# A change to a kernel

A Trainium2 kernel in raw Bass. Each change is traced through the code before it is run; then its result is given, and at the end why.

## The inputs

From the reference program:

~~~python
kernel_name = 'mk_seq_postln_d4_jaxref_r8_fd84b2'
~~~

The reference program's inputs, by name, type and shape:

~~~text
L0_attn_x: float32 [8, 256, 128]
L0_attn_phazor: float32 [128, 2]
L0_attn_phazor_init: float32 [128, 2]
L0_attn_last_conv_re: float32 [128]
L0_attn_last_conv_im: float32 [128]
L0_ffn_router_w: float32 [8, 128]
L0_ffn_w_gate: float32 [8, 256, 128]
L0_ffn_w_up: float32 [8, 256, 128]
L0_ffn_w_down: float32 [8, 128, 256]
L1_attn_wq: float32 [128, 128]
L1_attn_wk: float32 [128, 128]
L1_attn_wv: float32 [128, 128]
L1_attn_wo: float32 [128, 128]
L1_ffn_g1: float32 [128]
L1_ffn_g2: float32 [128]
L1_ffn_Wq: float32 [128, 128]
L1_ffn_Wkc: float32 [32, 128]
L1_ffn_Wvc: float32 [32, 128]
L1_ffn_Wo: float32 [128, 128]
L1_ffn_Wr: float32 [8, 128]
L1_ffn_expert_bias: float32 [8]
L1_ffn_sW1: float32 [128, 128]
L1_ffn_sW2: float32 [128, 128]
L1_ffn_sW3: float32 [128, 128]
L1_ffn_eW1: float32 [8, 128, 128]
L1_ffn_eW2: float32 [8, 128, 128]
L1_ffn_eW3: float32 [8, 128, 128]
L2_attn_Wq: float32 [128, 128]
L2_attn_bq: float32 [128]
L2_attn_Wk: float32 [128, 128]
L2_attn_bk: float32 [128]
L2_attn_Wv: float32 [128, 128]
L2_attn_bv: float32 [128]
L2_attn_Wo: float32 [128, 128]
L2_attn_bo: float32 [128]
L2_ffn_integration_weight: float32 [128]
L2_ffn_mu: float32 [128]
L2_ffn_router_w1: float32 [128, 32]
L2_ffn_router_b1: float32 [32]
L2_ffn_router_w2: float32 [32, 8]
L2_ffn_router_b2: float32 [8]
L2_ffn_halt_w1: float32 [128, 32]
L2_ffn_halt_b1: float32 [32]
L2_ffn_halt_w2: float32 [32, 1]
L2_ffn_halt_b2: float32 [1]
L2_ffn_expert_w1: float32 [8, 256, 64]
L2_ffn_expert_b1: float32 [8, 64]
L2_ffn_expert_w2: float32 [8, 64, 384]
L2_ffn_expert_b2: float32 [8, 384]
L2_ffn_shared_w1: float32 [256, 64]
L2_ffn_shared_b1: float32 [64]
L2_ffn_shared_w2: float32 [64, 384]
L2_ffn_shared_b2: float32 [384]
L2_ffn_shared_weight: float32 []
L2_ffn_refine_w1: float32 [128, 256]
L2_ffn_refine_b1: float32 [256]
L2_ffn_refine_w2: float32 [256, 128]
L2_ffn_refine_b2: float32 [128]
L3_attn_q_w: float32 [128, 128]
L3_attn_q_b: float32 [128]
L3_attn_k_w: float32 [128, 128]
L3_attn_k_b: float32 [128]
L3_attn_v_w: float32 [128, 128]
L3_attn_v_b: float32 [128]
L3_attn_pk_w: float32 [128, 128]
L3_attn_pk_b: float32 [128]
L3_attn_pv_w: float32 [128, 128]
L3_attn_pv_b: float32 [128]
L3_ffn_centroid: float32 [8, 128]
L3_ffn_Wg: float32 [8, 128, 342]
L3_ffn_bg: float32 [8, 342]
L3_ffn_W1: float32 [8, 128, 342]
L3_ffn_b1: float32 [8, 342]
L3_ffn_W2: float32 [8, 342, 128]
L3_ffn_b2: float32 [8, 128]
~~~

## The kernel

This version passes the check below. Parts that the changes do not touch are left out, as marked.

~~~python
from contextlib import ExitStack
import concourse.bass as bass
from concourse import mybir
ALU = mybir.AluOpType
ACT = mybir.ActivationFunctionType
F32 = mybir.dt.float32
BF16 = mybir.dt.bfloat16
U32 = mybir.dt.uint32
AX_X = mybir.AxisListType.X
D = 128
SEQ = 256
BATCH = 8
CHUNKS = 2
PER_CHUNK = 2
PASSES = BATCH // (CHUNKS * PER_CHUNK)
TOK = SEQ * PER_CHUNK
TILES = TOK // 128
# ... lines 18 to 25 left out
RING_H, RING_S = 8, 3
# ... lines 27 to 38 left out
W_DYN = dict(ro_w1=32, ro_w2=8, ha_w1=32, ha_w2=128, ex_w1=1024, ex_w2=1536, sh_w1=128, sh_w2=384,
# ... lines 40 to 48 left out
    def at(self, *event):
        return self.order[event]
def spread(ap, axis, n):
    dims = [list(x) for x in ap.ap]
    return bass.AP(ap.tensor, ap.offset, dims[:axis] + [[0, n]] + dims[axis:])
def build(nc, x_in, packs, out):
    with ExitStack() as ctx:
        def sb(name, shape, dt=F32):
            return ctx.enter_context(nc.sbuf_tensor(name, shape, dt))
# ... lines 58 to 62 left out
        CH = range(CHUNKS)
        B2 = range(PER_CHUNK)
# ... lines 65 to 67 left out
        def part(pack, name):
            at = 0
            for n, width in PACKS[pack].items():
                if n == name:
                    return w[pack][:, at:at + width]
                at += width
            raise KeyError(name)
        ident = part("const", "ident")
# ... lines 76 to 78 left out
        hid = sb("hid", [128, RING_H, TOK])
# ... lines 80 to 87 left out
        stats = sb("stats", [128, TILES, 6])
        mv = sb("mv", [128, TILES, 2])
        rstd = sb("rstd", [128, TILES])
        expo = sb("expo", [128, 3, 4])
        small = sb("small", [128, 14, 64])
# ... lines 93 to 101 stand in the diff
        def slot(i):
            return work[:, i, :]
# ... lines 104 to 116 left out
        filled = ctx.enter_context(nc.semaphore("psum_filled"))
# ... lines 118 to 139 left out
        resid = signal("resid", [(s, c) for s in ("C", "D1", "E", "F", "G") for c in CH])
        roped = signal("roped", [(c, n) for c in CH for n in ("q", "qs", "k", "ks")])
        rope_sum = signal("rope_sum", [(c, n) for c in CH for n in ("q", "k")])
        v_ready = signal("v_ready", [(s, c) for s in ("C", "D1") for c in CH])
        lat_qk = signal("lat_qk", [(c, n) for c in CH for n in ("q", "k")])
        units = [("C", c, u) for c in CH for u in range(4)] + [("D1", c, u) for c in CH for u in range(8)]
        masked = signal("masked", [u for u in units if u[0] == "C"])
        maxed = signal("maxed", units)
        probs = signal("probs", units)
        probs_t = signal("probs_t", units)
        attended = signal("attended", units)
        att_t = signal("att_t", [(s, c) for s in ("C", "D1") for c in CH])
        loc_qk = signal("loc_qk", [(c, n) for c in CH for n in ("q", "k")])
        loc_v = signal("loc_v", [(c, b) for c in CH for b in B2])
        lunits = [(c, b, j) for c in CH for b in B2 for j in range(4)]
        loc_masked = signal("loc_masked", lunits)
        loc_max = signal("loc_max", lunits)
        loc_shift = signal("loc_shift", lunits)
        loc_exp = signal("loc_exp", lunits)
        loc_inv = signal("loc_inv", lunits)
        loc_p = signal("loc_p", lunits)
        loc_pt = signal("loc_pt", lunits)
        loc_own = signal("loc_own", [(c, b, h) for c in CH for b in B2 for h in range(2)])
        loc_out = signal("loc_out", [(c, b, h) for c in CH for b in B2 for h in range(2)])
# ... lines 164 to 193 left out
        def bank(*key):
            return ps[fills[key] % BANKS]
        def full(*key):
            return fills[key] + 1
# ... lines 198 to 201 left out
        def tiles(ap):
            return ap.rearrange("p (t d) -> p t d", t=TILES)
        FFN = {
            "B": (8, 2, 128, "ffn0"),
            "D2": (9, 1, 128, "ffn1"),
# ... lines 207 to 213 stand in the diff
            return 8 + 5 * c
        def a_k(c):
            return 9 + 5 * c
        def a_v(c):
            return 10 + 5 * c
        def a_o(c):
# ... lines 220 to 226 stand in the diff
        def slot_weight(c, k):
# ... lines 228 to 242 left out
        def _(pe):
            readers = []
            def begin(key, *drained_by):
                n = len(readers)
                if n >= BANKS:
                    for s, e in readers[n - BANKS]:
                        pe.wait_ge(s.s, s.at(*e))
                fills[key] = n
                readers.append(drained_by)
                return ps[n % BANKS]
            def turned(key, src, *drained_by):
                bk = begin(key, *drained_by)
                for t in range(TILES):
                    last = nc.tensor.transpose(bk[:, t * 128:(t + 1) * 128], src(t), ident)
                last.then_inc(filled, 1)
            def chunk_turned(s, c, norm, src):
                pe.wait_ge(normed.s, normed.at(norm, c))
                turned((s, c, "xt"), lambda t: src[:, c, t, :], (xt_ready, (s, c)))
            def whole(key, lhsT, rhs, rows, *drained_by):
                bk = begin(key, *drained_by)
                nc.tensor.matmul(seqs(bk[0:rows, :]) if len(rhs.shape) == 3 else bk[0:rows, :], lhsT, rhs,
                                 start=True, stop=True).then_inc(filled, 1)
            def by_token(key, lhsT, rhs, cols, *drained_by):
                bk = begin(key, *drained_by)
# ... lines 267 to 271 left out
            def experts(s, c):
                n_e, nf, rows, pack = FFN[s]
# ... lines 274 to 286 left out
                pe.wait_ge(landed[pack], 16)
                for e in range(n_e):
                    for f in range(nf):
                        j = e * nf + f
                        whole((s, c, "gate", j), gate[:, j * rows:(j + 1) * rows], xtv(c), rows,
                              (silu, (s, c, j)))
                        whole((s, c, "up", j), up[:, j * rows:(j + 1) * rows], xtv(c), rows,
                              (hidden, (s, c, j)))
# ... lines 295 to 307 stand in the diff
                    if s == "C":
                        nc.tensor.matmul(bk[:, 0:128], q[r, b * 256:b * 256 + 128],
                                         k[r, b * 256:b * 256 + 128], start=True, stop=True)
                        last = nc.tensor.matmul(bk[:, 128:384], q[r, b * 256 + 128:b * 256 + 256],
                                                k[r, b * 256:b * 256 + 256], start=True, stop=True)
                    else:
                        for i in range(2):
                            last = nc.tensor.matmul(bk[:, i * 256:(i + 1) * 256],
# ... lines 316 to 332 stand in the diff
                    pe.wait_ge(probs_t.s, probs_t.at(s, c, u))
                    blocks = [(0, 0), (1, 0), (1, 1)] if s == "C" else [(0, 0), (0, 1), (1, 0), (1, 1)]
                    for i, (qt, key) in enumerate(blocks):
                        first = i == 0 or blocks[i - 1][0] != qt
                        end = i == len(blocks) - 1 or blocks[i + 1][0] != qt
# ... lines 338 to 369 stand in the diff
                    bk = begin(("E", c, "v", b), (loc_v, (c, b)))
                    for i in range(4):
                        for h in range(2):
                            last = nc.tensor.matmul(bk[64 * h:64 * h + 64, i * 128:(i + 1) * 128],
# ... lines 374 to 395 stand in the diff
                    for half in range(2):
                        bk = begin(("E", c, "av", b, half), (loc_own, (c, b, half)))
                        r = slice(64 * half, 64 * half + 64)
                        for j in range(4):
# ... lines 400 to 421 stand in the diff
                pe.wait_ge(ro_hid.s, ro_hid.at(c))
# ... lines 423 to 425 left out
                bk = begin(("F", c, "oht"), (oh_t, (c,)))
# ... lines 427 to 435 left out
            def dynamics_step(n, c):
# ... lines 437 to 439 left out
                for h in HN:
                    bk = begin(("F", n, c, h), (gelu, (n, c, h)))
                    rows = 32 if h == "halt" else 64 if h == "sh" else 128
# ... lines 443 to 493 left out
            def look_back(c):
# ... lines 495 to 502 left out
                by_token(("G", c, "v"), xt_tile(c), part(wt, "v"), 128, (look_v, (c, "v")))
# ... lines 504 to 527 left out
                av = look_e(c)
# ... lines 529 to 550 left out
            with pe.Fori(0, PASSES) as p:
# ... lines 552 to 563 left out
                for c in CH:
                    chunk_turned("C", c, "b", x)
                    pe.wait_ge(xt_ready.s, xt_ready.at("C", c))
                    pe.wait_ge(landed["att1"], 16)
# ... lines 568 to 581 stand in the diff
                    by_token(("D2", c, "logits"), xt_tile(c), part("lat", "router"), E8, (logits, ("D2", c)))
                    experts("D2", c)
                for c in CH:
# ... lines 585 to 591 stand in the diff
                    pe.wait_ge(landed["dyn"], 16)
# ... lines 593 to 622 left out
        def _(dve):
# ... lines 624 to 631 left out
            def step(ins):
                after(mark(ins))
# ... lines 634 to 644 left out
            dve.wait_ge(landed["cols"], 16)
# ... lines 646 to 688 left out
            def norm(n, c, src):
                for t in range(TILES):
                    last = V.bn_stats(stats[:, t, :], src(t))
                step(last)
                for t in range(TILES):
                    last = V.bn_aggr(mv[:, t, :], stats[:, t, :])
                last.then_inc(power_in.s, 1)
                dve.wait_ge(power_in.s, power_in.at(n, c))
                dve.wait_ge(power_out.s, power_out.at(n, c))
                for t in range(TILES):
                    last = V.tensor_scalar(x[:, c, t, :], src(t), mv[:, t, 0:1], rstd[:, t:t + 1],
                                           ALU.subtract, ALU.mult)
                last.then_inc(normed.s, 1)
                dve.wait_ge(normed.s, normed.at(n, c))
# ... lines 703 to 780 left out
                step(V.tensor_tensor(lg, lg, spread(part("rows", "e_bias"), 1, TILES), ALU.add))
# ... lines 782 to 817 left out
            def experts(s, c, router):
                n_e, nf, rows, pack = FFN[s]
# ... lines 820 to 835 left out
                for e in range(n_e):
# ... lines 837 to 851 left out
                    if e >= 1:
# ... lines 853 to 871 stand in the diff
                        V.tensor_reduce(nm[:, 0:1], sm[:, 0:128], AX_X, ALU.max, negate=True)
                        V.tensor_reduce(nm[:, 1:2], sm[:, 128:384], AX_X, ALU.max,
                                        negate=True).then_inc(maxed.s, 1)
                    else:
# ... lines 876 to 896 stand in the diff
                dve.wait_ge(resid.s, resid.at(s, c))
                if bias is not None:
# ... lines 899 to 927 stand in the diff
                        v = own.rearrange("p (i h q) -> p i h q", i=4, h=4)
                        V.tensor_tensor(v, bank("E", c, "av", b, half).rearrange("p (i h q) -> p i h q", i=4, h=4),
                                        spread(spread(part("const", "own_head"), 1, 4), 3, 32),
                                        ALU.mult).then_inc(loc_own.s, 1)
                        dve.wait_ge(loc_own.s, loc_own.at(c, b, half))
# ... lines 933 to 945 stand in the diff
                softmax_in("F", c, lg)
                top = top2(softmax_out("F", c))
                step(V.tensor_tensor(small1(S_M), top[:, :, 0], top[:, :, 1], ALU.add))
                step(V.reciprocal(small1(S_A), small1(S_M)))
# ... lines 950 to 1001 left out
            def look_back(c):
                prod = seqs(slot(G_PROD))
                for name, dst, bias, rows in (("v", tiles(slot(G_V)), "v_b", 128), ("vp", tiles(slot(G_VPREV))[0:32], "v_b", 32),
                                              ("pv", tiles(slot(G_PV)), "pv_b", 128)):
                    dve.wait_ge(filled, full("G", c, name))
                    V.tensor_tensor(dst, tiles(bank("G", c, name)[0:rows, :]),
                                    spread(part("rows", bias)[0:rows, :], 1, TILES), ALU.add).then_inc(look_v.s, 1)
# ... lines 1009 to 1028 left out
                V.tensor_scalar(small1(S_P), bank("G", c, "dot")[:, 0:TILES], scale, None,
                                ALU.mult).then_inc(look_dot.s, 1)
# ... lines 1031 to 1056 left out
                dve.wait_ge(filled, full("G", c, "av"))
                for t in range(TILES):
                    last = V.scalar_tensor_tensor(x[:, c, t, :], bank("G", c, "av")[:, t * 128:(t + 1) * 128],
                                                  small1(S_M)[:, t:t + 1], x[:, c, t, :], ALU.mult, ALU.add)
                last.then_inc(resid.s, 1)
                dve.wait_ge(resid.s, resid.at("G", c))
            with dve.Fori(0, PASSES) as p:
# ... lines 1064 to 1090 left out
                for c in CH:
                    q, k = seqs(slot(a_q(c))), seqs(slot(a_k(c)))
                    for name, dst, tab in (("q", slot(a_q(c)), "ropeC"), ("qs", slot(A_T1), "ropeS"),
                                           ("k", slot(a_k(c)), "ropeC"), ("ks", slot(A_T2), "ropeS")):
                        dve.wait_ge(filled, full("C", c, name))
                        if c == 1 and name in ("qs", "ks"):
# ... lines 1097 to 1108 stand in the diff
                    dve.wait_ge(resid.s, resid.at("D1", c))
                    rms("d2", c, lambda t: y[:, t, :])
                    step(V.tensor_tensor(x[:, c], x[:, c], y, ALU.add))
                for c in CH:
                    latent_router_a(c)
# ... lines 1114 to 1121 stand in the diff
                    if i == 0:
                        dynamics_pick(*nc_)
# ... lines 1124 to 1127 left out
                for c in CH:
                    dve.wait_ge(filled, full("F", c, "zt"))
                    V.scalar_tensor_tensor(x[:, c], x[:, c], 2.0, tiles(bank("F", c, "zt")[:]), ALU.mult,
                                           ALU.add).then_inc(resid.s, 1)
                    dve.wait_ge(resid.s, resid.at("F", c))
# ... lines 1133 to 1136 left out
                for c in CH:
# ... lines 1138 to 1140 left out
                    V.tensor_tensor(x[:, c], tiles(bank("H", c, "b2")[:]), x[:, c], ALU.add).then_inc(b2_in.s, 1)
# ... lines 1142 to 1145 left out
        def _(act):
            A = nc.scalar
            count = [0]
            def step(ins):
                ins.then_inc(act_step, 1)
                count[0] += 1
                act.wait_ge(act_step, count[0])
# ... lines 1153 to 1161 left out
            def turned(s, c, gain=None):
                act.wait_ge(filled, full(s, c, "xt"))
                src = seqs(bank(s, c, "xt")[:])
                if gain is None:
                    A.activation(xtv(c), src, ACT.Copy).then_inc(xt_ready.s, 1)
                else:
                    A.activation(xtv(c), src, ACT.Copy, scale=gain).then_inc(xt_ready.s, 1)
            def small_exp(s, c, cols):
                act.wait_ge(exp_in.s, exp_in.at(s, c))
                A.activation(small[:, 11, 0:cols], small[:, 10, 0:cols], ACT.Exp).then_inc(exp_out.s, 1)
            def experts(s, c, routers):
                n_e, nf, rows, pack = FFN[s]
                for j in range(n_e * nf):
# ... lines 1175 to 1177 left out
                    src, dst = bank(s, c, "gate", j)[0:rows, :], gate_act[0:rows, j % RING_S, :]
                    if s == "H":
                        A.activation(dst, src, ACT.Silu, bias=col("bg", j, rows)).then_inc(silu.s, 1)
                    else:
# ... lines 1182 to 1223 stand in the diff
                for h in range(4):
                    last = A.activation(q4[:, :, h, :], src, ACT.Identity, bias=cc(C_BQM + h),
                                        scale=part("const", "head_rows")[:, h:h + 1])
                last.then_inc(loc_qk.s, 1)
# ... lines 1228 to 1244 stand in the diff
                             bias=col("ro_b1", 0, 32)).then_inc(ro_hid.s, 1)
                small_exp("F", c, TILES * E8)
                act.wait_ge(filled, full("F", c, "oht"))
                A.copy(oht(c), seqs(bank("F", c, "oht")[0:32, :]))
                A.copy(ohb[:, c, :], bank("F", c, "oht")[0:32, :]).then_inc(oh_t.s, 1)
                for k in range(2):
                    act.wait_ge(filled, full("F", c, "wb", k))
                    A.activation(slot_weight(c, k), bank("F", c, "wb", k)[:], ACT.Copy,
                                 scale=cc(C_OMSW)).then_inc(slot_w.s, 1)
            def dynamics_hidden(n, c):
# ... lines 1255 to 1258 left out
                for h in HN:
                    act.wait_ge(filled, full("F", n, c, h))
                    rows, dst, bias = {"halt": (32, F_HALT, col("ha_b1", 0, 32)),
# ... lines 1262 to 1288 left out
            def refine(c):
# ... lines 1290 to 1294 left out
                A.activation(slot(F_REF + 3 * c + 2), bank("F", c, "refined")[:], ACT.Identity, bias=cc(C_RB2),
                             scale=col("iw")).then_inc(ref_out.s, 1)
            def look_back(c):
# ... lines 1298 to 1303 left out
                A.copy(pht[:, c, :, 1:1 + SEQ], seqs(bank("G", c, "ph")[:])).then_inc(look.s, 1)
# ... lines 1305 to 1312 left out
                A.activation(small[:, 11, 0:TILES], small[:, 10, 0:TILES], ACT.Exp).then_inc(look_exp.s, 1)
                act.wait_ge(filled, full("G", c, "own"))
                A.copy(slot(G_AT), bank("G", c, "own")[:]).then_inc(look_at.s, 1)
                act.wait_ge(filled, full("G", c, "prev"))
                A.copy(slot(G_APREV)[0:32, :], bank("G", c, "prev")[0:32, :]).then_inc(look_at.s, 1)
            with act.Fori(0, PASSES) as p:
                act.wait_ge(input_landed, 16 * CHUNKS * p + 16 * CHUNKS)
                act.sem_inc(pass_begun, 1)
                for c in CH:
                    turned("B", c)
                    experts("B", c, {1: ("B", 64)})
                for c in CH:
# ... lines 1325 to 1331 stand in the diff
                        act.wait_ge(filled, full("D1", c, name))
# ... lines 1333 to 1345 stand in the diff
                for i, nc_ in enumerate(its):
# ... lines 1347 to 1357 left out
                for c in CH:
                    turned("H", c)
                    experts("H", c, {2: ("H", 4)})
                    act.wait_ge(filled, full("H", c, "wt"))
                    A.copy(slot(H_WT + c)[0:E8, :], bank("H", c, "wt")[0:E8, :]).then_inc(we_t.s, 1)
                act.sem_inc(pass_done, 1)
        @block.gpsimd
        def _(pool):
            G = nc.gpsimd
# ... lines 1367 to 1377 left out
            def step(ins):
                ins.then_inc(pool_step, 1)
                count[0] += 1
                pool.wait_ge(pool_step, count[0])
            def power(n, c):
# ... lines 1383 to 1390 left out
                    step(G.tensor_scalar(rstd[:], rstd[:], RMS_EPS, 1.0, ALU.add, ALU.mult))
# ... lines 1392 to 1397 stand in the diff
                for c in CH:
                    G.tensor_tensor(seqs(slot(8 * c + 1)), xtv(c), spread(inject[:, 1, :], 1, 2),
# ... lines 1400 to 1402 left out
                    G.tensor_tensor(gr, gr, spread(turn[:, 0, 0:256], 1, 2), ALU.mult).then_inc(conv_cos.s, 1)
# ... lines 1404 to 1406 left out
                for c in CH:
# ... lines 1408 to 1429 stand in the diff
                        power(n, c)
                for c in CH:
# ... lines 1432 to 1435 left out
        def _(sp):
# ... lines 1437 to 1495 left out
    def f(name):
        return np.asarray(i[name])
# ... lines 1498 to 1509 left out
    cols = dict(
        ph_re=column(ph[:, 0]), ph_im=column(ph[:, 1]), pi_re=column(pi[:, 0]), pi_im=column(pi[:, 1]),
        lc_re=column(f("L0_attn_last_conv_re")), lc_im=column(f("L0_attn_last_conv_im")),
        g1=column(f("L1_ffn_g1")), g2=column(f("L1_ffn_g2")), bq=column(f("L2_attn_bq")),
        bk=column(f("L2_attn_bk")), q_b=column(f("L3_attn_q_b")), k_b=column(f("L3_attn_k_b")),
        pk_b=column(f("L3_attn_pk_b")), mu=column(f(g + "mu")), iw=column(f(g + "integration_weight")),
# ... lines 1516 to 1520 left out
    rows = dict(bv=across(f("L2_attn_bv")), bo=across(f("L2_attn_bo")), e_bias=across(f("L1_ffn_expert_bias")),
                ro_b2=across(f(g + "router_b2")), v_b=across(f("L3_attn_v_b")), pv_b=across(f("L3_attn_pv_b")),
                centroid=f("L3_ffn_centroid").T)
# ... lines 1524 to 1535 left out
    att2 = dict(q=f("L2_attn_Wq"), k=f("L2_attn_Wk"), v=f("L2_attn_Wv"), o=f("L2_attn_Wo"))
# ... lines 1537 to 1553 left out
    return dict(cols=cols, const=const, stage=const, rows=rows, ffn0=ffn0, att1=att1, lat=lat, ffn1=ffn1, att2=att2,
                dyn=dyn, att3=att3, ffn3=ffn3)
# ... lines 1556 to 1564 left out
    for pack, parts in pack_inputs(inputs).items():
# ... lines 1566 to 1574 left out
~~~

## The check

Each version is built for the chip and then run in the instruction-level simulator with its race detector on. The run must end, and the outputs must be finite and agree with the reference within bounds. A version can fail by a data race, a semaphore race, a deadlock, NaN or inf, wrong values, a read of memory that it has not written, or a refusal by the build. The simulator fills memory that was never written with NaN and refuses most reads of bytes that still belong to an earlier tile. The race detector takes semaphore waits and drains, with what follows from them, as order. Queue order serves between TensorE's matmuls and transposes, except in the row-tile case below; on another engine it does not order a compute instruction's write after an earlier compute instruction's read, whatever the distance. It also counts as data races, when nothing orders them, two engines on one PSUM bank and 32-partition quadrant, reads included; two matmuls from different row tiles of one tiling mode into one bank and quadrant; and two Pool instructions in which different Q7 cores both read or both write the same 16 partitions, the cores being counted from each operand's start partition. A wait on an engine's compute instruction covers its earlier compute instructions. Most reads of SBUF or PSUM bytes last written under another tensor's name are refused, padding included.

## Change 1, to the kernel above

~~~diff
--- before.py
+++ after.py
@@ -93,9 +93,9 @@
         idx = sb("idx", [128, TILES, E8], U32)
         oh = sb("oh", [128, TILES, 4, E8])
         dense = sb("dense", [128, CHUNKS, TILES, E8])
-        rowsum = sb("rowsum", [128, 4, 2])
-        negmax = sb("negmax", [128, 4, 2])
-        lsm = sb("lsm", [128, 4, 2, 8])
+        rowsum = sb("rowsum", [128, 8, 2])
+        negmax = sb("negmax", [128, 8, 2])
+        lsm = sb("lsm", [128, 8, 2, 8])
         ohb = sb("ohb", [32, CHUNKS, TOK], BF16)
         slot_b = sb("slot_b", [32, 8 * 128], BF16)
         ps = [ctx.enter_context(nc.psum_tensor(f"bank{i}", [128, TOK], F32)) for i in range(BANKS)]
@@ -207,7 +207,7 @@
             "H": (8, 3, M3, "ffn3"),
         }
         ATT = {"C": (2, 64, "att1"), "D1": (4, 32, "lat")}
-        A_S, A_P, A_PT = (0, 1), (2, 3), (4, 5)
+        A_S, A_P, A_PT = (0, 1, 20), (2, 3, 21), (4, 5, 22)
         A_T1, A_T2 = 6, 7
         A_Y = 18
         def a_q(c):
@@ -220,7 +220,10 @@
             return 11 + 5 * c
         def a_ot(c):
             return 12 + 5 * c
-        L_S, L_PT, L_Q, L_V, L_O, L_OWN = 0, 4, 8, 16, 20, 22
+        L_S, L_Q, L_V, L_O, L_OWN = 0, 8, 16, 20, 22
+        batches = [(c, b) for c in CH for b in B2]
+        def local_slot(c, b, j):
+            return lunits.index((c, b, j)) % 8
         def local_q(c):
             return work[:, L_Q + 4 * c:L_Q + 4 * c + 4, :].rearrange("p s (n q) -> p (s n) q", q=128)
         F_EX, F_SH, F_HALT, F_CTRL, F_VEL, F_HS, F_XM, F_REF = 2, 6, 7, 8, 20, 22, 23, 2
@@ -295,13 +298,18 @@
                     if e >= 1:
                         down_product(e - 1)
                 down_product(n_e - 1)
-            def attention(s, c):
+            def attention(s):
                 heads, hd, pack = ATT[s]
-                q, k, v, o = (slot(f(c)) for f in (a_q, a_k, a_v, a_o))
-                vt = v[:, 0:TILES * heads * hd // (4 if s == "D1" else 1)].rearrange("p (t d) -> p t d", t=TILES)
-                n_u = PER_CHUNK * heads
-                def scores(u):
+                todo = [u[1:] for u in units if u[0] == s]
+                def scores(c, u):
                     b, h = divmod(u, heads)
+                    q, k = slot(a_q(c)), slot(a_k(c))
+                    if u == 0:
+                        pe.wait_ge(v_ready.s, v_ready.at(s, c))
+                        if s == "C":
+                            pe.wait_ge(rope_sum.s, rope_sum.at(c, "k"))
+                        else:
+                            pe.wait_ge(lat_qk.s, lat_qk.at(c, "k"))
                     r = slice(h * hd, (h + 1) * hd)
                     drained = (masked, (s, c, u)) if s == "C" else (probs, (s, c, u))
                     bk = begin((s, c, "score", u), drained)
@@ -316,17 +324,19 @@
                                                     q[r, b * 256 + i * 128:b * 256 + i * 128 + 128],
                                                     k[r, b * 256:b * 256 + 256], start=True, stop=True)
                     last.then_inc(filled, 1)
-                def turn_probs(u):
-                    n = units.index((s, c, u)) % 2
+                def turn_probs(c, u):
+                    n = units.index((s, c, u)) % 3
                     bk = begin((s, c, "pt", u), (probs_t, (s, c, u)))
                     pe.wait_ge(probs.s, probs.at(s, c, u))
                     for i in range(3 if s == "C" else 4):
                         last = nc.tensor.transpose(bk[:, i * 128:(i + 1) * 128],
                                                    slot(A_P[n])[:, i * 128:(i + 1) * 128], ident)
                     last.then_inc(filled, 1)
-                def values(u):
+                def values(c, u):
                     b, h = divmod(u, heads)
-                    n = units.index((s, c, u)) % 2
+                    n = units.index((s, c, u)) % 3
+                    v = slot(a_v(c))
+                    vt = v[:, 0:TILES * heads * hd // (4 if s == "D1" else 1)].rearrange("p (t d) -> p t d", t=TILES)
                     pt = slot(A_PT[n])
                     vc = slice(h * hd, (h + 1) * hd) if s == "C" else slice(0, 32)
                     bk = begin((s, c, "av", u), (attended, (s, c, u)))
@@ -338,32 +348,29 @@
                         last = nc.tensor.matmul(bk[:, qt * hd:(qt + 1) * hd], pt[:, i * 128:(i + 1) * 128],
                                                 vt[:, 2 * b + key, vc], start=first, stop=end)
                     last.then_inc(filled, 1)
-                pe.wait_ge(v_ready.s, v_ready.at(s, c))
-                if s == "C":
-                    pe.wait_ge(rope_sum.s, rope_sum.at(c, "k"))
-                else:
-                    pe.wait_ge(lat_qk.s, lat_qk.at(c, "k"))
-                scores(0)
-                for u in range(n_u):
-                    if u + 1 < n_u:
-                        scores(u + 1)
-                    turn_probs(u)
-                    if u >= 1:
-                        values(u - 1)
-                values(n_u - 1)
-                pe.wait_ge(attended.s, attended.at(s, c, n_u - 1))
-                ov = tiles(o)
-                turned((s, c, "ot"), lambda t: ov[:, t, :], (att_t, (s, c)))
-                ot = slot(a_ot(c))
-                bk = begin((s, c, "proj"), (resid, (s, c)))
-                pe.wait_ge(att_t.s, att_t.at(s, c))
-                for t in range(TILES):
-                    last = nc.tensor.matmul(bk[:, t * 128:(t + 1) * 128], ot[:, t * 128:(t + 1) * 128],
-                                            part(pack, "o"), start=True, stop=True)
-                last.then_inc(filled, 1)
-            def local_attention(c):
+                scores(*todo[0])
+                scores(*todo[1])
+                for i, cu in enumerate(todo):
+                    if i + 2 < len(todo):
+                        scores(*todo[i + 2])
+                    turn_probs(*cu)
+                    if i >= 1:
+                        values(*todo[i - 1])
+                values(*todo[-1])
+                for c in CH:
+                    ov = tiles(slot(a_o(c)))
+                    pe.wait_ge(attended.s, attended.at(s, c, PER_CHUNK * heads - 1))
+                    turned((s, c, "ot"), lambda t: ov[:, t, :], (att_t, (s, c)))
+                for c in CH:
+                    ot = slot(a_ot(c))
+                    bk = begin((s, c, "proj"), (resid, (s, c)))
+                    pe.wait_ge(att_t.s, att_t.at(s, c))
+                    for t in range(TILES):
+                        last = nc.tensor.matmul(bk[:, t * 128:(t + 1) * 128], ot[:, t * 128:(t + 1) * 128],
+                                                part(pack, "o"), start=True, stop=True)
+                    last.then_inc(filled, 1)
+            def local_projections(c):
                 wt = "att2"
-                q4 = local_q(c)
                 whole(("E", c, "q"), part(wt, "q"), xtv(c), 128, (loc_qk, (c, "q")))
                 whole(("E", c, "k"), part(wt, "k"), xtv(c), 128, (loc_qk, (c, "k")))
                 for b in B2:
@@ -374,22 +381,24 @@
                                                     xt[:, c, b, 64 * i + 32 * h:64 * i + 32 * h + 64],
                                                     part(wt, "v"), start=True, stop=True)
                     last.then_inc(filled, 1)
-                pe.wait_ge(loc_qk.s, loc_qk.at(c, "k"))
-                def scores(b, j):
+            def local_attention():
+                def scores(c, b, j):
                     bk = begin(("E", c, "score", b, j), (loc_masked, (c, b, j)))
+                    q4 = local_q(c)
+                    pe.wait_ge(loc_qk.s, loc_qk.at(c, "k"))
                     r = slice(32 * j, 32 * j + 32)
                     for n in range(8):
                         last = nc.tensor.matmul(bk[:, n * 64:(n + 1) * 64], q4[r, 8 * b + n, :],
                                                 kt[r, c, b, 32 * n:32 * n + 64], start=True, stop=True)
                     last.then_inc(filled, 1)
-                def turn_probs(b, j):
+                def turn_probs(c, b, j):
                     bk = begin(("E", c, "pt", b, j), (loc_pt, (c, b, j)))
                     pe.wait_ge(loc_p.s, loc_p.at(c, b, j))
                     for i in range(4):
                         last = nc.tensor.transpose(bk[:, i * 128:(i + 1) * 128],
-                                                   slot(L_S + j)[:, i * 128:(i + 1) * 128], ident)
+                                                   slot(L_S + local_slot(c, b, j))[:, i * 128:(i + 1) * 128], ident)
                     last.then_inc(filled, 1)
-                def values(b):
+                def values(c, b):
                     vw = tiles(slot(L_V + 2 * c + b))
                     pe.wait_ge(loc_pt.s, loc_pt.at(c, b, 3))
                     pe.wait_ge(loc_v.s, loc_v.at(c, b))
@@ -400,22 +409,29 @@
                             for i in range(4):
                                 last = nc.tensor.matmul(bk[32 * j:32 * j + 32, i * 128:(i + 1) * 128],
                                                         vw[r, i, 32 * j:32 * j + 32],
-                                                        slot(L_PT + j)[r, i * 128:(i + 1) * 128],
+                                                        hid[r, local_slot(c, b, j), i * 128:(i + 1) * 128],
                                                         start=True, stop=True)
                         last.then_inc(filled, 1)
-                for b in B2:
+                def projection(c):
+                    ot = slot(L_O + c)
+                    bk = begin(("E", c, "proj"), (resid, ("E", c)))
+                    pe.wait_ge(loc_out.s, loc_out.at(c, 1, 1))
+                    for t in range(TILES):
+                        last = nc.tensor.matmul(bk[:, t * 128:(t + 1) * 128], ot[:, t * 128:(t + 1) * 128],
+                                                part("att2", "o"), start=True, stop=True)
+                    last.then_inc(filled, 1)
+                for j in range(4):
+                    scores(*batches[0], j)
+                for i, cb in enumerate(batches):
+                    for j in range(4 if i + 1 < len(batches) else 0):
+                        scores(*batches[i + 1], j)
+                    if i >= 1:
+                        values(*batches[i - 1])
                     for j in range(4):
-                        scores(b, j)
-                    for j in range(4):
-                        turn_probs(b, j)
-                    values(b)
-                ot = slot(L_O + c)
-                bk = begin(("E", c, "proj"), (resid, ("E", c)))
-                pe.wait_ge(loc_out.s, loc_out.at(c, 1, 1))
-                for t in range(TILES):
-                    last = nc.tensor.matmul(bk[:, t * 128:(t + 1) * 128], ot[:, t * 128:(t + 1) * 128],
-                                            part(wt, "o"), start=True, stop=True)
-                last.then_inc(filled, 1)
+                        turn_probs(*cb, j)
+                projection(0)
+                values(*batches[-1])
+                projection(1)
             def dynamics_router(c):
                 whole(("F", c, "ro"), part("dyn", "ro_w1"), xtv(c), 32, (ro_hid, (c,)))
                 rh = hid[:, c, :]
@@ -568,14 +584,14 @@
                     for name in ("q", "qs", "k", "ks"):
                         whole(("C", c, name), part("att1", name), xtv(c), 128, (roped, (c, name)))
                     by_token(("C", c, "v"), xt_tile(c), part("att1", "v"), 128, (v_ready, ("C", c)))
-                    attention("C", c)
+                attention("C")
                 for c in CH:
                     chunk_turned("D1", c, "d1", nx)
                     pe.wait_ge(xt_ready.s, xt_ready.at("D1", c))
                     for name in ("q", "k"):
                         whole(("D1", c, name), part("lat", name), xtv(c), 128, (lat_qk, (c, name)))
                     by_token(("D1", c, "v"), xt_tile(c), part("lat", "v"), 32, (v_ready, ("D1", c)))
-                    attention("D1", c)
+                attention("D1")
                 for c in CH:
                     chunk_turned("D2", c, "d2", nx)
                     pe.wait_ge(xt_ready.s, xt_ready.at("D2", c))
@@ -585,7 +601,8 @@
                     chunk_turned("E", c, "d", x)
                     pe.wait_ge(xt_ready.s, xt_ready.at("E", c))
                     pe.wait_ge(landed["att2"], 16)
-                    local_attention(c)
+                    local_projections(c)
+                local_attention()
                 for c in CH:
                     chunk_turned("F", c, "e", x)
                     pe.wait_ge(xt_ready.s, xt_ready.at("F", c))
@@ -853,19 +870,19 @@
                         add_expert(e - 1)
                 add_expert(n_e - 1)
                 dve.wait_ge(mixed.s, mixed.at(s, c, n_e - 1))
-            def attention(s, c):
+            def attention(s):
                 heads, hd, pack = ATT[s]
-                n_u = PER_CHUNK * heads
+                todo = [u[1:] for u in units if u[0] == s]
                 scale = 1.0 if s == "C" else float(1.0 / hd ** 0.5)
-                def maxima(u):
+                def maxima(c, u):
                     n = units.index((s, c, u))
                     bk = bank(s, c, "score", u)
                     dve.wait_ge(filled, full(s, c, "score", u))
-                    nm = negmax[:, n % 4, :]
+                    nm = negmax[:, n % 8, :]
                     if s == "C":
-                        sm = slot(A_S[n % 2])
-                        if n >= 2:
-                            dve.wait_ge(probs.s, probs.at(*units[n - 2]))
+                        sm = slot(A_S[n % 3])
+                        if n >= 3:
+                            dve.wait_ge(probs.s, probs.at(*units[n - 3]))
                         V.tensor_tensor(sm[:, 0:384], bk[:, 0:384], part("const", "causal"),
                                         ALU.add).then_inc(masked.s, 1)
                         dve.wait_ge(masked.s, masked.at(s, c, u))
@@ -876,21 +893,21 @@
                         step(V.tensor_reduce(nm, bk[:].rearrange("p (i k) -> p i k", i=2), AX_X, ALU.max,
                                              negate=True))
                         V.tensor_scalar(nm, nm, scale, None, ALU.mult).then_inc(maxed.s, 1)
-                def normalise(u):
+                def normalise(c, u):
                     n = units.index((s, c, u))
                     b, h = divmod(u, heads)
                     dve.wait_ge(probs.s, probs.at(s, c, u))
-                    step(V.reciprocal(rowsum[:, n % 4, :], rowsum[:, n % 4, :]))
+                    step(V.reciprocal(rowsum[:, n % 8, :], rowsum[:, n % 8, :]))
                     dve.wait_ge(filled, full(s, c, "av", u))
                     o = tiles(slot(a_o(c)))[:, 2 * b:2 * b + 2, h * hd:(h + 1) * hd]
                     V.tensor_tensor(o, bank(s, c, "av", u)[:, 0:2 * hd].rearrange("p (i d) -> p i d", i=2),
-                                    spread(rowsum[:, n % 4, :], 2, hd), ALU.mult).then_inc(attended.s, 1)
-                for u in range(n_u):
-                    maxima(u)
-                    if u >= 2:
-                        normalise(u - 2)
-                normalise(n_u - 2)
-                normalise(n_u - 1)
+                                    spread(rowsum[:, n % 8, :], 2, hd), ALU.mult).then_inc(attended.s, 1)
+                for i, cu in enumerate(todo):
+                    maxima(*cu)
+                    if i >= 3:
+                        normalise(*todo[i - 3])
+                for cu in todo[-3:]:
+                    normalise(*cu)
             def add_projection(s, c, bias=None):
                 dve.wait_ge(filled, full(s, c, "proj"))
                 V.tensor_tensor(x[:, c], tiles(bank(s, c, "proj")[:]), x[:, c], ALU.add).then_inc(resid.s, 1)
@@ -899,29 +916,31 @@
                     step(V.tensor_tensor(x[:, c], x[:, c], spread(bias, 1, TILES), ALU.add))
             def x_tiles(c):
                 return lambda t: x[:, c, t, :]
-            def local_attention(c):
+            def local_values(c):
                 for b in B2:
                     dve.wait_ge(filled, full("E", c, "v", b))
                     V.tensor_tensor(tiles(slot(L_V + 2 * c + b)), tiles(bank("E", c, "v", b)[:]),
                                     spread(part("rows", "bv"), 1, 4), ALU.add).then_inc(loc_v.s, 1)
+            def local_attention():
                 def maxima(u):
                     i = lunits.index(u)
-                    s8 = slot(L_S + u[2])
-                    dve.wait_ge(filled, full("E", c, "score", *u[1:]))
-                    if i >= 4:
-                        q = lunits[i - 4]
+                    s8 = slot(L_S + i % 8)
+                    dve.wait_ge(filled, full("E", u[0], "score", *u[1:]))
+                    if i >= 8:
+                        q = lunits[i - 8]
                         dve.wait_ge(filled, full("E", q[0], "pt", *q[1:]))
-                    V.scalar_tensor_tensor(s8, bank("E", c, "score", *u[1:])[:], float(1.0 / 8 ** 0.5),
+                    V.scalar_tensor_tensor(s8, bank("E", u[0], "score", *u[1:])[:], float(1.0 / 8 ** 0.5),
                                            part("const", "window"), ALU.mult, ALU.add).then_inc(loc_masked.s, 1)
                     dve.wait_ge(loc_masked.s, loc_masked.at(*u))
-                    V.tensor_reduce(lsm[:, u[2], 0, :], s8.rearrange("p (n k) -> p n k", n=8), AX_X,
+                    V.tensor_reduce(lsm[:, i % 8, 0, :], s8.rearrange("p (n k) -> p n k", n=8), AX_X,
                                     ALU.max).then_inc(loc_max.s, 1)
                 def sums(u):
+                    i = lunits.index(u) % 8
                     dve.wait_ge(loc_exp.s, loc_exp.at(*u))
-                    step(V.tensor_reduce(lsm[:, u[2], 1, :], slot(L_S + u[2]).rearrange("p (n k) -> p n k", n=8),
+                    step(V.tensor_reduce(lsm[:, i, 1, :], slot(L_S + i).rearrange("p (n k) -> p n k", n=8),
                                          AX_X, ALU.add))
-                    V.reciprocal(lsm[:, u[2], 1, :], lsm[:, u[2], 1, :]).then_inc(loc_inv.s, 1)
-                def gather(b):
+                    V.reciprocal(lsm[:, i, 1, :], lsm[:, i, 1, :]).then_inc(loc_inv.s, 1)
+                def gather(c, b):
                     own, o = slot(L_OWN), slot(L_O + c).rearrange("p (b i h q) -> p b i h q", b=2, i=4, h=2)
                     for half in range(2):
                         dve.wait_ge(filled, full("E", c, "av", b, half))
@@ -933,13 +952,21 @@
                         V.tensor_reduce(o[:, b, :, half, :], v.rearrange("p i h q -> p i q h"), AX_X,
                                         ALU.add).then_inc(loc_out.s, 1)
                         dve.wait_ge(loc_out.s, loc_out.at(c, b, half))
-                for b in B2:
+                def finish(c):
+                    add_projection("E", c, part("rows", "bo"))
+                    norm("e", c, x_tiles(c))
+                for j in range(4):
+                    maxima((*batches[0], j))
+                for i, cb in enumerate(batches):
+                    for j in range(4 if i + 1 < len(batches) else 0):
+                        maxima((*batches[i + 1], j))
                     for j in range(4):
-                        maxima((c, b, j))
-                    for j in range(4):
-                        sums((c, b, j))
-                    gather(b)
-                add_projection("E", c, part("rows", "bo"))
+                        sums((*cb, j))
+                    if i >= 1:
+                        gather(*batches[i - 1])
+                finish(0)
+                gather(*batches[-1])
+                finish(1)
             def dynamics_router(c):
                 lg = read_logits("F", c)
                 step(V.tensor_tensor(lg, lg, spread(part("rows", "ro_b2"), 1, TILES), ALU.add))
@@ -1097,12 +1124,13 @@
                             dve.wait_ge(rope_sum.s, rope_sum.at(0, name[0]))
                         V.tensor_tensor(seqs(dst), seqs(bank("C", c, name)[:]),
                                         spread(part("const", tab), 1, 2), ALU.mult).then_inc(roped.s, 1)
-                    attention("C", c)
+                attention("C")
+                for c in CH:
                     add_projection("C", c)
                     norm("c", c, x_tiles(c))
                     rms("d1", c, x_tiles(c))
-                for c in CH:
-                    attention("D1", c)
+                attention("D1")
+                for c in CH:
                     y = tiles(slot(A_Y + c))
                     dve.wait_ge(filled, full("D1", c, "proj"))
                     V.tensor_tensor(y, tiles(bank("D1", c, "proj")[:]), x[:, c], ALU.add).then_inc(resid.s, 1)
@@ -1114,8 +1142,8 @@
                     experts("D2", c, {1: latent_router_b, 2: latent_router_c})
                     norm("d", c, x_tiles(c))
                 for c in CH:
-                    local_attention(c)
-                    norm("e", c, x_tiles(c))
+                    local_values(c)
+                local_attention()
                 for c in CH:
                     dynamics_router(c)
                 for i, nc_ in enumerate(its):
@@ -1182,42 +1210,44 @@
                         A.activation(dst, src, ACT.Silu).then_inc(silu.s, 1)
                     if j in routers:
                         small_exp(routers[j][0], c, routers[j][1])
-            def attention(s, c):
+            def attention(s):
                 heads, hd, pack = ATT[s]
-                n_u = PER_CHUNK * heads
-                def exponentials(u):
+                todo = [u[1:] for u in units if u[0] == s]
+                def exponentials(c, u):
                     n = units.index((s, c, u))
                     act.wait_ge(maxed.s, maxed.at(s, c, u))
-                    if n >= 2:
-                        q = units[n - 2]
+                    if n >= 3:
+                        q = units[n - 3]
                         act.wait_ge(filled, full(q[0], q[1], "pt", q[2]))
-                    if n >= 4:
-                        act.wait_ge(attended.s, attended.at(*units[n - 4]))
-                    pr, nm, rs = slot(A_P[n % 2]), negmax[:, n % 4, :], rowsum[:, n % 4, :]
+                    if n >= 8:
+                        act.wait_ge(attended.s, attended.at(*units[n - 8]))
+                    pr, nm, rs = slot(A_P[n % 3]), negmax[:, n % 8, :], rowsum[:, n % 8, :]
                     if s == "C":
-                        src, cuts, scale = slot(A_S[n % 2]), ((0, 128), (128, 384)), 1.0
+                        src, cuts, scale = slot(A_S[n % 3]), ((0, 128), (128, 384)), 1.0
                     else:
                         src, cuts, scale = bank(s, c, "score", u), ((0, 256), (256, 512)), float(hd ** -0.5)
                     for i, (lo, hi) in enumerate(cuts):
                         last = A.activation(pr[:, lo:hi], src[:, lo:hi], ACT.Exp, bias=nm[:, i:i + 1], scale=scale,
                                             accum_out=rs[:, i:i + 1])
                     last.then_inc(probs.s, 1)
-                def turned_probs(u):
+                def turned_probs(c, u):
                     n = units.index((s, c, u))
                     act.wait_ge(filled, full(s, c, "pt", u))
-                    if n >= 2:
-                        q = units[n - 2]
+                    if n >= 3:
+                        q = units[n - 3]
                         act.wait_ge(filled, full(q[0], q[1], "av", q[2]))
                     cols = 384 if s == "C" else 512
-                    A.copy(slot(A_PT[n % 2])[:, 0:cols], bank(s, c, "pt", u)[:, 0:cols]).then_inc(probs_t.s, 1)
-                exponentials(0)
-                for u in range(n_u):
-                    if u + 1 < n_u:
-                        exponentials(u + 1)
-                    turned_probs(u)
-                act.wait_ge(filled, full(s, c, "ot"))
-                A.copy(slot(a_ot(c)), bank(s, c, "ot")[:]).then_inc(att_t.s, 1)
-            def local_attention(c):
+                    A.copy(slot(A_PT[n % 3])[:, 0:cols], bank(s, c, "pt", u)[:, 0:cols]).then_inc(probs_t.s, 1)
+                exponentials(*todo[0])
+                exponentials(*todo[1])
+                for i, cu in enumerate(todo):
+                    if i + 2 < len(todo):
+                        exponentials(*todo[i + 2])
+                    turned_probs(*cu)
+                for c in CH:
+                    act.wait_ge(filled, full(s, c, "ot"))
+                    A.copy(slot(a_ot(c)), bank(s, c, "ot")[:]).then_inc(att_t.s, 1)
+            def local_projections(c):
                 q4 = local_q(c).rearrange("p n (h q) -> p n h q", h=4)
                 act.wait_ge(filled, full("E", c, "q"))
                 src = bank("E", c, "q")[:].rearrange("p (n q) -> p n q", q=32)
@@ -1228,17 +1258,21 @@
                 act.wait_ge(filled, full("E", c, "k"))
                 A.activation(kt[:, c, :, PAD:PAD + SEQ], seqs(bank("E", c, "k")[:]), ACT.Identity,
                              bias=col("bk")).then_inc(loc_qk.s, 1)
-                for b in B2:
+            def local_attention():
+                def exponentials(c, b):
                     for j in range(4):
+                        s8 = slot(L_S + local_slot(c, b, j))
                         act.wait_ge(loc_shift.s, loc_shift.at(c, b, j))
-                        A.activation(slot(L_S + j), slot(L_S + j), ACT.Exp).then_inc(loc_exp.s, 1)
+                        A.activation(s8, s8, ACT.Exp).then_inc(loc_exp.s, 1)
+                exponentials(*batches[0])
+                for i, (c, b) in enumerate(batches):
+                    if i + 1 < len(batches):
+                        exponentials(*batches[i + 1])
                     for j in range(4):
                         act.wait_ge(filled, full("E", c, "pt", b, j))
-                        i = lunits.index((c, b, j))
-                        if i >= 4:
-                            pc, pb, _ = lunits[i - 4]
-                            act.wait_ge(filled, full("E", pc, "av", pb, 1))
-                        A.copy(slot(L_PT + j), bank("E", c, "pt", b, j)[:]).then_inc(loc_pt.s, 1)
+                        if i >= 2:
+                            act.wait_ge(filled, full("E", batches[i - 2][0], "av", batches[i - 2][1], 1))
+                        A.copy(hid[:, local_slot(c, b, j), :], bank("E", c, "pt", b, j)[:]).then_inc(loc_pt.s, 1)
             def dynamics_router(c):
                 act.wait_ge(filled, full("F", c, "ro"))
                 A.activation(hid[0:32, c, :], bank("F", c, "ro")[0:32, :], ACT.Gelu,
@@ -1325,7 +1359,7 @@
                     turned("C", c)
                     act.wait_ge(filled, full("C", c, "v"))
                     A.copy(slot(a_v(c)), bank("C", c, "v")[:]).then_inc(v_ready.s, 1)
-                    attention("C", c)
+                attention("C")
                 for c in CH:
                     turned("D1", c, col("g1"))
                     for name, dst in (("q", a_q(c)), ("k", a_k(c))):
@@ -1333,13 +1367,14 @@
                         A.copy(slot(dst), bank("D1", c, name)[:]).then_inc(lat_qk.s, 1)
                     act.wait_ge(filled, full("D1", c, "v"))
                     A.copy(slot(a_v(c))[:, 0:128], bank("D1", c, "v")[:, 0:128]).then_inc(v_ready.s, 1)
-                    attention("D1", c)
+                attention("D1")
                 for c in CH:
                     turned("D2", c, col("g2"))
                     experts("D2", c, {0: ("D2", 32), 1: ("D2w", 4)})
                 for c in CH:
                     turned("E", c)
-                    local_attention(c)
+                    local_projections(c)
+                local_attention()
                 for c in CH:
                     turned("F", c)
                     dynamics_router(c)
@@ -1392,6 +1427,22 @@
                 else:
                     step(G.tensor_scalar(rstd[:], mv[:, :, 1], LN_EPS, 1.0, ALU.add, ALU.mult))
                 G.tensor_tensor(rstd[:], rstd[:], expo[:, 0, :], ALU.pow).then_inc(power_out.s, 1)
+            def local_attention():
+                def scaled(c, b, row, sem, at, op, done):
+                    for j in range(4):
+                        i = local_slot(c, b, j)
+                        v = slot(L_S + i).rearrange("p (n k) -> p n k", n=8)
+                        pool.wait_ge(sem, at(c, b, j))
+                        G.tensor_tensor(v, v, spread(lsm[:, i, row, :], 2, 64), op).then_inc(done, 1)
+                def shift(c, b):
+                    scaled(c, b, 0, loc_max.s, loc_max.at, ALU.subtract, loc_shift.s)
+                def divide(c, b):
+                    scaled(c, b, 1, loc_inv.s, loc_inv.at, ALU.mult, loc_p.s)
+                shift(*batches[0])
+                for i, cb in enumerate(batches):
+                    if i + 1 < len(batches):
+                        shift(*batches[i + 1])
+                    divide(*cb)
             with pool.Fori(0, PASSES) as p:
                 pool.wait_ge(input_landed, 16 * CHUNKS * p + 16 * CHUNKS)
                 pool.sem_inc(pass_begun, 1)
@@ -1408,22 +1459,14 @@
                     for name, dst, t in (("q", a_q(c), A_T1), ("k", a_k(c), A_T2)):
                         pool.wait_ge(roped.s, roped.at(c, name + "s"))
                         G.tensor_tensor(slot(dst), slot(dst), slot(t), ALU.add).then_inc(rope_sum.s, 1)
+                for c in CH:
                     power("c", c)
                     power("d1", c)
                 for n in ("d2", "d"):
                     for c in CH:
                         power(n, c)
-                for c in CH:
-                    for b in B2:
-                        for j in range(4):
-                            pool.wait_ge(loc_max.s, loc_max.at(c, b, j))
-                            v = slot(L_S + j).rearrange("p (n k) -> p n k", n=8)
-                            G.tensor_tensor(v, v, spread(lsm[:, j, 0, :], 2, 64),
-                                            ALU.subtract).then_inc(loc_shift.s, 1)
-                        for j in range(4):
-                            pool.wait_ge(loc_inv.s, loc_inv.at(c, b, j))
-                            v = slot(L_S + j).rearrange("p (n k) -> p n k", n=8)
-                            G.tensor_tensor(v, v, spread(lsm[:, j, 1, :], 2, 64), ALU.mult).then_inc(loc_p.s, 1)
+                local_attention()
+                for c in CH:
                     power("e", c)
                 for n in ("f", "g"):
                     for c in CH:
~~~

### Trace

1. Hunks in order.
- `rowsum`, `negmax`, `lsm` grow from 4 to 8 entries.
- `A_S`, `A_P`, `A_PT` gain slots 20, 21, 22. `L_PT` goes, and `L_S` now spans work slots 0..7.
- PE `attention(s)` runs both chunks in one pipeline, with scores two ahead. Waits on `v_ready`, `rope_sum`, `lat_qk` move into `scores`; `ot` and `proj` come at the end.
- PE local attention splits into projections and a four-batch pipeline, with turned probabilities in `hid`.
- DVE `attention`, `local_values`, `local_attention`, `finish` follow; ACT follows.
- Pool: `local_attention`, with `power("c")`, `power("d1")`, `power("e")` in separate loops.

2. Sizes. `rowsum` and `negmax` add 32 bytes each per partition, `lsm` adds 4*2*8*4 = 256: 320 bytes. The full SBUF total is not printed. `hid` is `[128, RING_H, TOK]` with RING_H 8, so `local_slot` 0..7 fits. Its dtype is F32. Slots 20..22 are already used by `L_O`, `L_OWN`, so they exist.

3. Can PE `attention("C")` block on banks? A bank is 512 fp32 = 2 KiB and a partition has eight. Number fills from the first C `xt`: projections 0..11, s0 12, s1 13, s2 14, t0 15, s3 16, t1 17, v0 18, s4 19, t2 20, v1 21, s5 22, t3 23, v2 24, s6 25, t4 26.
- t3 needs t0 copied: ACT trip 0.
- t4 needs v0 `attended`: DVE `normalise(0)` follows `maxima(3)`, and s3 and v0 are both issued earlier.
- v(i-1) needs `probs_t` of i-1, which ACT gives after `exponentials(i+1)`. That needs `maxima(i+1)`, which follows `normalise(i-3)` and so needs av(i-3), issued on PE trip i-2.
- Last trips: t6, v5, t7, v6, v7, ot0, ot1, proj0, proj1. DVE ends with `todo[-3:]`, normalising 5, 6, 7. `attended` for u 3 of c 1 is therefore reached before ot1.
No cycle in C.

4. D1 has 16 units and scores drain by `probs`. With s0 at m: t2 at m+8 needs probs 0, v1 at m+9 needs probs 1, s5 at m+10 needs probs 2, v2 at m+12 needs probs 3, t4 at m+14 needs attended 0, v3 at m+15 needs probs 4. ACT issues probs 4 on trip 2, after only `maxed` 4 and pt 1. s4 at m+7 precedes. This also closes.

5. Reuse in units. Global n: C 0..7, D1 8..23.
- `A_S[n % 3]`: `if n >= 3: dve.wait_ge(probs.s, probs.at(*units[n - 3]))` covers ACT's read, and `maxed` before it covers DVE's own reductions.
- `A_P[n % 3]`: ACT waits pt n-3. At n=8 that is unit 5, slot 21, `("C",1,"pt",1)`, long filled.
- `A_PT[n % 3]`: ACT waits av n-3.
- `rowsum[n % 8]`: ACT waits `attended` n-8; n=16 waits for unit 8, done at DVE trip 3 after maxima 11.
- `negmax[n % 8]` in D1: no direct wait in `maxima`. Before maxima n, DVE has done `normalise` of todo i-4, which waits its `probs`; on the first D1 trips every C unit is normalised. Ordered.

6. Are operands ready? `scores` with u == 0 waits `v_ready` and `rope_sum.at(c, "k")`. Pool now adds chunk 1's ropes before `power("c", 0)`, which matters because DVE reaches `norm("c", 0)` only after the full C attention. The c == 1 `qs` write still waits for chunk 0's sum. The power order remains c,d1 for c=0, then for c=1, matching DVE's loop. `todo = [u[1:] ...]` gives (c, u), as each function expects.

7. Local pipeline banks, from s0: batch-0 scores 0..3, batch-1 scores 4..7, pt0 8..11, scores2 12..15, av0 16,17, pt1 18..21, scores3 22..25, av1 26,27, pt2 28..31, av2 32,33, pt3 34..37, proj0 38, av3 39,40, proj1 41.
- 16 needs pt0 copied: ACT does exp0, exp1, copy0; exp1 needs Pool shift1 and DVE maxima1, both ahead of divide0 and sums0.
- 24 needs av0 drained by `loc_own`: DVE gather0 comes after sums1, and exp1 is done.
- 26 needs pt1 copied after exp2; Pool issues shift2 before divide1.
- 34 needs av1 drained: gather1 on DVE trip 2.
- 38 needs `loc_out.at(0, 1, 1)`, also gather1.
- 40 needs av2 drained: gather2 on DVE trip 3, before `finish(0)`.
`finish(0)` waits proj0, which PE issues before av3; its norm waits Pool's `power("e", 0)`, issued after divide3, whose sums3 precede. No cycle.

8. Local reuse. For i=8 (slot 0) DVE waits pt of unit 0. That transpose waited `loc_p`, hence Pool's divide, DVE's reciprocal and ACT's exp. Both `lsm` rows are covered too. `hid` slot 0 for batch 2: ACT waits `av` half 1 of batch 0; PE's in-order completion (the Trainium skill, TensorE page) covers half 0. `L_OWN` reuse follows the `loc_out` wait after each reduction.

9. `hid` before and after E. The D2 down products read it on PE ahead of E's transposes, whose `filled` ACT awaits. F's ACT write to `hid[0:32, c, :]` waits the `ro` fill, issued after all local values. Same tensor name, and the full 512 columns and 128 partitions are written before `hid[r, ...]` is read.

10. Work slots at phase edges. E's DVE writes to 4..7 follow E score fills, after D1's PT reads and Pool's `A_T1`, `A_T2` reads (behind `rope_sum`, PE, `filled`). `L_O`, `L_OWN` 20..22 are written after av fills, past every D1 use. Other users of 20..22 are in omitted lines; C's writes follow C fills or `maxed`.

11. Row tiles and collisions. The PSUM page of the Trainium skill forbids different row tiles writing one bank and quadrant together. D1 heads and local j each have their own bank; `values` uses one 64-row group per half and bank. D1's ACT score read follows `maxed`, so DVE and ACT do not meet there. Pool touches only `work` and `lsm`, full partitions, with each core on its own.

12. Increment orders: `att_t`, `resid`, `loc_v`, `loc_qk`, `loc_out` all keep c-major order, each signal from one engine, so the `at` values stay valid.

13. The riskiest accesses are the unguarded `negmax[n % 8]` write, closed by `dve.wait_ge(probs.s, probs.at(s, c, u))` in `normalise`, and `hid` reuse, closed by the `av` wait at `i >= 2`. No printed line leads to a failure; the residue is the unseen users of slots 20..22 and the SBUF total. The forecast is a pass.

Verdict before the run: it passes the check (chance of passing: 88 in 100).

### Result

The version passed the check.

## Why change 1 passed

A near version deadlocked:

~~~text
DeadlockException: Deadlock detected!
simulate(): machine quiescent with 41 timeline(s) still parked — deadlock:
  core 0 I-1207: parked on SemWait { wait: SyncWait { sync_type: semaphore, id: 150, ant_name: Some("loc_masked"), wait_mode: sem_ge_imm, wait_value: Some(1), wait_reg: None }, receive_overhead_ns: 12 }
  core 0 I-3709: parked on SemWait { wait: SyncWait { sync_type: semaphore, id: 122, ant_name: Some("psum_filled"), wait_mode: sem_ge_imm, wait_value: Some(267), wait_reg: None }, receive_overhead_ns: 7 }
[cut]
~~~

From that version to this one:

~~~diff
--- before.py
+++ after.py
@@ -926,9 +926,9 @@
                     i = lunits.index(u)
                     s8 = slot(L_S + i % 8)
-                    dve.wait_ge(filled, full("E", c, "score", *u[1:]))
+                    dve.wait_ge(filled, full("E", u[0], "score", *u[1:]))
                     if i >= 8:
                         q = lunits[i - 8]
                         dve.wait_ge(filled, full("E", q[0], "pt", *q[1:]))
-                    V.scalar_tensor_tensor(s8, bank("E", c, "score", *u[1:])[:], float(1.0 / 8 ** 0.5),
+                    V.scalar_tensor_tensor(s8, bank("E", u[0], "score", *u[1:])[:], float(1.0 / 8 ** 0.5),
                                            part("const", "window"), ALU.mult, ALU.add).then_inc(loc_masked.s, 1)
                     dve.wait_ge(loc_masked.s, loc_masked.at(*u))
~~~

The change moves `maxima` out of a per-chunk function into `local_attention()`, which has no `c` argument. The chunk must therefore come from the unit, and `dve.wait_ge(filled, full("E", u[0], "score", *u[1:]))` takes it from there, as does `bank("E", u[0], "score", *u[1:])`.

The near version wrote `c` in both places. That name then resolves to the loop variable of the enclosing DVE function, left at 1 by `for c in CH: local_values(c)`. For the first unit (0,0,0), DVE waited for the fill of chunk 1's score. Counted from the first local score as 0, that is fill 12.

PE issues scores 0..7 and then `turn_probs` as fill 8. With eight banks, `begin` waits for fill 0's reader, `loc_masked` at 1. DVE makes that increment only after its wait on fill 12, so neither moves.

The message fits. One instruction is parked on `loc_masked` with value 1, likely PE's `begin` for fill 8. Another is parked on `psum_filled` with value 267, likely DVE's misnamed wait. The deciding rule is in the code: a key must name the unit's own fill, and a bank is refilled only after its reader has signalled. With `u[0]`, DVE waits for fill 0, already issued.

The trace in hindsight. Step 7 decided it. Its fill numbers recount correctly (16 needs 8, 24 needs 16, 26 needs 18, 34 needs 26, 40 needs 32), but it takes for granted that each DVE `maxima` waits on its own unit's score. No step quotes the `u[0]` key; step 6 checks argument order only for `todo`, in the other attention.

Step 11 is false in "Pool touches only `work` and `lsm`": `power`, which the change also moves, writes `rstd` and reads `mv` and `expo`. Step 4 is inexact in "after only `maxed` 4 and pt 1": that unit is n = 12, so ACT also waits `attended` of `units[4]`, a C unit that DVE has already normalised, and the conclusion stands.

The eight-bank count rests on a left-out definition of `BANKS`; the near message's `loc_masked` value 1 agrees with it. Steps 2, 9 and 10 lean on left-out lines for the SBUF total and for other users of `hid` and of slots 20..22. The pass settles those doubts for the build and simulator; a chip run was not run.

To carry over. When a per-chunk helper becomes one that spans all chunks, check every fill key and bank key inside its nested functions for a loop variable that still resolves in the enclosing scope, and take the chunk from the unit.
